# Rescheduling the end of the last chunk: leftover FFN matmuls on the tensor engine and the variance rows on the vector engine

A Trainium2 kernel in raw Bass for eight cores, reviewed for correctness before it was run.

## The reference

~~~python
import numpy as np
import jax
import jax.numpy as jnp
def _softmax(x, axis=-1):
    return jax.nn.softmax(x, axis=axis)
def _gelu(x):
    return jax.nn.gelu(x, approximate=True)
def _silu(x):
    return jax.nn.silu(x)
def _sigmoid(x):
    return jax.nn.sigmoid(x)
def _layernorm(x, axis=-1, eps=1e-5):
    m = jnp.mean(x, axis=axis, keepdims=True)
    v = jnp.var(x, axis=axis, keepdims=True)
    return (x - m) / jnp.sqrt(v + eps)
def _scatter_add(tgt, idx, src, axis=0):
    return tgt.at[idx].add(src)
def _segment_sum(src, seg, n):
    return jax.ops.segment_sum(src, seg, n)
kernel_name = 'mk_seq_postln_d1_jaxref_2048_860b9f'
def setup_inputs(seed: int = 0):
    np.random.seed(seed)
    _w = jnp.asarray
    def _L0_attn_setup():
        import jax, jax.numpy as jnp
        import numpy as np
        D_INNER = 2048
        D_STATE = 16
        DT_RANK = 128
        BATCH = 2
        SEQLEN = 2048
        key = jax.random.key(seed)
        ks = jax.random.split(key, 5)
        x = jax.random.normal(ks[0], (BATCH, SEQLEN, D_INNER), dtype=jnp.float32)
        x_proj_w = jax.random.normal(ks[1], (DT_RANK + 2 * D_STATE, D_INNER), dtype=jnp.float32) * (1.0 / np.sqrt(D_INNER))
        dt_proj_w = jax.random.normal(ks[2], (D_INNER, DT_RANK), dtype=jnp.float32) * (1.0 / np.sqrt(DT_RANK))
        dt_proj_b = jax.random.normal(ks[3], (D_INNER,), dtype=jnp.float32) * 0.1
        a_init = jnp.broadcast_to(jnp.arange(1, D_STATE + 1, dtype=jnp.float32)[None, :], (D_INNER, D_STATE))
        A_log = jnp.log(a_init)
        D_param = jnp.ones((D_INNER,), dtype=jnp.float32)
        return {'x': x, 'x_proj_w': x_proj_w, 'dt_proj_w': dt_proj_w, 'dt_proj_b': dt_proj_b, 'A_log': A_log, 'D_param': D_param}
    _L0_attn_in = _L0_attn_setup()
    def _L0_ffn_setup():
        import jax, jax.numpy as jnp
        import numpy as np
        EPS = 1e-07
        CURVATURE = 1.0
        MAX_NORM_RATIO = 0.99
        B, L, N, K = (4, 2048, 2048, 2048)
        def _ternary_init(key, n, k):
            rand = jax.random.normal(key, (n, k), dtype=jnp.float32)
            threshold = 0.5 * jnp.mean(jnp.abs(rand))
            return jnp.where(rand > threshold, 1.0, jnp.where(rand < -threshold, -1.0, 0.0)).astype(jnp.float32)
        key = jax.random.key(seed)
        kx, kw = jax.random.split(key)
        x = jax.random.normal(kx, (B, L, N), dtype=jnp.float32)
        weight = _ternary_init(kw, N, K)
        scale = jnp.full((K,), 1.0 / np.sqrt(N), dtype=jnp.float32)
        return {'x': x, 'weight': weight, 'scale': scale}
    _L0_ffn_in = _L0_ffn_setup()
    _d = {
        "L0_attn_x": _L0_attn_in["x"],
        "L0_attn_x_proj_w": _L0_attn_in["x_proj_w"],
        "L0_attn_dt_proj_w": _L0_attn_in["dt_proj_w"],
        "L0_attn_dt_proj_b": _L0_attn_in["dt_proj_b"],
        "L0_attn_A_log": _L0_attn_in["A_log"],
        "L0_attn_D_param": _L0_attn_in["D_param"],
        "L0_ffn_weight": _L0_ffn_in["weight"],
        "L0_ffn_scale": _L0_ffn_in["scale"],
    }
    _x0 = _d["L0_attn_x"]
    _d["L0_attn_x"] = jax.random.normal(jax.random.fold_in(jax.random.key(seed), 1), (8, 2048, 2048), dtype=_x0.dtype)
    del _x0
    return _d
def reference(L0_attn_x, L0_attn_x_proj_w, L0_attn_dt_proj_w, L0_attn_dt_proj_b, L0_attn_A_log, L0_attn_D_param, L0_ffn_weight, L0_ffn_scale):
    def _L0_attn_ref(x, x_proj_w, dt_proj_w, dt_proj_b, A_log, D_param):
        import jax, jax.numpy as jnp
        import numpy as np
        D_INNER = 2048
        D_STATE = 16
        DT_RANK = 128
        BATCH = 2
        SEQLEN = 2048
        dt_rank = dt_proj_w.shape[1]
        d_state = A_log.shape[1]
        x_dbl = jnp.einsum('bld,kd->blk', x, x_proj_w)
        delta_un = x_dbl[..., :dt_rank]
        Bm = x_dbl[..., dt_rank:dt_rank + d_state]
        Cm = x_dbl[..., dt_rank + d_state:]
        delta = jax.nn.softplus(jnp.einsum('blr,dr->bld', delta_un, dt_proj_w) + dt_proj_b)
        A = -jnp.exp(A_log)
        delta_a_exp = jnp.exp(jnp.einsum('bld,dn->bldn', delta, A))
        delta_b_x = jnp.einsum('bld,bln,bld->bldn', delta, Bm, x)
        dae_t = jnp.moveaxis(delta_a_exp, 1, 0)
        dbx_t = jnp.moveaxis(delta_b_x, 1, 0)
        C_t = jnp.moveaxis(Cm, 1, 0)
        def step(state, inp):
            dae, dbx, c = inp
            state = dae * state + dbx
            y = jnp.einsum('bdn,bn->bd', state, c)
            return (state, y)
        init = jnp.zeros((x.shape[0], x.shape[2], d_state), dtype=x.dtype)
        _, ys = jax.lax.scan(step, init, (dae_t, dbx_t, C_t))
        y = jnp.moveaxis(ys, 0, 1)
        return y + x * D_param
    def _L0_ffn_ref(x, weight, scale):
        import jax, jax.numpy as jnp
        import numpy as np
        EPS = 1e-07
        CURVATURE = 1.0
        MAX_NORM_RATIO = 0.99
        B, L, N, K = (4, 2048, 2048, 2048)
        def _ternary_init(key, n, k):
            rand = jax.random.normal(key, (n, k), dtype=jnp.float32)
            threshold = 0.5 * jnp.mean(jnp.abs(rand))
            return jnp.where(rand > threshold, 1.0, jnp.where(rand < -threshold, -1.0, 0.0)).astype(jnp.float32)
        sqrt_c = jnp.sqrt(jnp.float32(CURVATURE))
        out = jnp.einsum('bln,nk->blk', x, weight) * scale
        v_norm = jnp.maximum(jnp.linalg.norm(out, axis=-1, keepdims=True), EPS)
        scaled_norm = sqrt_c * v_norm
        out = out * (jnp.tanh(scaled_norm) / (scaled_norm + EPS))
        max_norm = MAX_NORM_RATIO / sqrt_c
        o_norm = jnp.maximum(jnp.linalg.norm(out, axis=-1, keepdims=True), EPS)
        out = out * jnp.minimum(max_norm / o_norm, 1.0)
        return out.astype(x.dtype)
    x = L0_attn_x
    x = _layernorm(x + _L0_attn_ref(x, L0_attn_x_proj_w, L0_attn_dt_proj_w, L0_attn_dt_proj_b, L0_attn_A_log, L0_attn_D_param), axis=-1)
    x = _layernorm(x + _L0_ffn_ref(x, L0_ffn_weight, L0_ffn_scale), axis=-1)
    return x
~~~

## The kernel before

This version passed the check below.

Parts that the change does not touch are left out, as marked.

~~~python
import numpy as np
import ml_dtypes
import concourse.bass as bass
import concourse.mybir as mybir
from concourse.bass_utils import run_bass_kernel_spmd
from contextlib import ExitStack
F32 = mybir.dt.float32
BF16 = mybir.dt.bfloat16
AF = mybir.ActivationFunctionType
ALU = mybir.AluOpType
L = 2048
DM = 2048
NST = 16
TL = 512
NCH = L // TL
NDT = DM // 128
NKT = 16
NTB = TL // 128
NP = NST // 2
STEPS = NDT * NP
NK = NCH * STEPS
NJ = NCH * NDT
EPS_LN = 1e-5
EPS_F = 1e-7
MAXN = 0.99
RD = 1.0 / DM
SEMS = (
# ... lines 28 to 43 left out
TP = (1, 3, 5)
GP = (0, 2, 4, 6, 7)
NTP = len(TP)
LAST = NCH - 1
S_MEAN = 10
S_MROW = 18
S_FFN = 13
S_RT = 13
S_SRR = (48, 52, 56, 60)
S_VAR = 62
S_SEE = (71, 74, 77, 80)
S_V2 = 82
RT_LAST = (120, 121, 121, 123, 123, 125, 125)
S_WR = (100, 103, 106, 109, 112, 115)
S_R2 = (89, 98, 107, 116)
FFN_STEP = 5
S_BC = 90
S_DU = 106
S_XQ = (48, 56, 64, 76)
S_XQ0 = (20, 30, 44, 74)
S_CAST = 4
S_SUM = 14
SUM_GAP = 7
NH = 2
LAG = 7
P_FFN = 72
P_STEP = 3
NR = 26
NG = 5
ROWS = ("m2", "srd", "var", "ve", "epse", "v2r", "v2", "num", "a", "w1", "d",
        "f1", "o", "om", "f2", "ff")
PER_TB = ("nm0", "nm", "mm", "bq")
ROWS_LAST = ("m2", "srd", "var", "ve", "epse", "rs2", "sb", "v2r", "v2",
             "num", "a", "d", "rd", "f1", "o", "om", "ro", "f2", "ff", "ffe",
             "ffs", "mean2", "two", "mm", "q1", "q", "arg", "nmr")
AROWS_LAST = ("lv", "v", "w", "lnq", "rq")
ST_LAG = 3
SRR_LAST = (5, 7, 9, 11)
AROWS = ("lnve", "rs2", "lv", "v", "w", "ld", "rd", "lo", "ro")
# ... lines 83 to 110 left out
PART = partial_tiles()
def part_at(st):
    return min(max(P_STEP * (st - P_FFN), 0), sum(PART))
def part_done(kt):
    return P_FFN - (-sum(PART[:kt + 1]) // P_STEP)
def rest_places():
    sizes = [("r", 40), ("e", 8), ("w0", 16), ("w1", 16), ("d", 128)]
    places, i, at = [], 0, 0
    for kt in range(NKT):
        n = NDT - PART[kt]
        while at + n > sizes[i][1]:
            i, at = i + 1, 0
# ... lines 123 to 125 left out
REST = rest_places()
N_EARLY = sum(where in ("r", "e") for where, at in REST)
# ... lines 128 to 132 left out
class K:
    def build(s):
# ... lines 135 to 150 left out
        with ExitStack() as ctx:
            def sb(name, shape, dt):
                return ctx.enter_context(nc.sbuf_tensor(name, shape, dt))
# ... lines 154 to 200 left out
            pa = ctx.enter_context(nc.psum_tensor("pa", [128, 2048], F32))
            pb = ctx.enter_context(nc.psum_tensor("pb", [128, 2048], F32))
# ... lines 203 to 211 left out
            s.sem = {nm: ctx.enter_context(nc.semaphore(nm)) for nm in SEMS}
# ... lines 213 to 235 left out
    def w_rest_in(s, kt):
        where, at = REST[kt]
        flat = {"r": s.r_b[:, 12:22, :].rearrange("p s t -> p (s t)"),
# ... lines 239 to 241 left out
                "d": s.diagB[:].rearrange("p k b n t -> p (k b n t)")}[where]
        return flat[:, at * 128:(at + NDT - PART[kt]) * 128].rearrange(
            "p (d k) -> p d k", k=128)
    def w_rest(s, kt, dt):
        return s.w_rest_in(kt)[:, dt - PART[kt], :]
    def e_last(s, kt):
        if kt < 2 * NG:
# ... lines 249 to 257 left out
    def sync_program(s, e):
        S = s.sem
# ... lines 260 to 267 left out
        s.sync_ut(e, 1)
        for k in range(NK):
            c, st = divmod(k, STEPS)
            j, p = divmod(k, NP)
# ... lines 272 to 280 left out
            for kt in range(N_EARLY):
                if c == LAST and st == S_WR[kt]:
                    s.load_w_rest(e, kt)
            if k < NK and p - 1 in TP:
                s.sync_ht(e, j, TP.index(p - 1))
            if p == 3 and 2 <= j + 1 < NJ:
# ... lines 287 to 316 left out
    def sync_tokens(s, e, c, st):
        S = s.sem
# ... lines 319 to 331 left out
    def sync_et_last(s, e, kt):
        S = s.sem
# ... lines 334 to 339 left out
    def sync_out(s, e, c, tb):
        S = s.sem
# ... lines 342 to 345 left out
    def sync_ht(s, e, j, w):
        S = s.sem
# ... lines 348 to 355 left out
    def sync_bc(s, e, c):
        S = s.sem
# ... lines 358 to 369 left out
    def sync_crep(s, e, c, p):
        S = s.sem
# ... lines 372 to 379 left out
    def sync_ut(s, e, j):
        S = s.sem
# ... lines 382 to 387 left out
    def transpose_r(s, e, c, i):
        S = s.sem
# ... lines 390 to 395 left out
    def load_w(s, e, g):
        S = s.sem
# ... lines 398 to 400 left out
        if g >= NCH * NKT:
            n = PART[g % NKT]
        if g >= NCH * NKT + 2:
            e.wait_ge(S["part_mm"], g - NCH * NKT - 1)
# ... lines 405 to 409 left out
    def load_w_rest(s, e, kt):
        S = s.sem
# ... lines 412 to 418 left out
        elif where == "d":
            e.wait_ge(S["b_mm"], NK)
        else:
            e.wait_ge(S["part_mm"], NKT - 1 if where == "w0" else NKT)
        e.dma_start(out=s.w_rest_in(kt), in_=s.wbf_d[kt, :, PART[kt]:NDT, :]
                    ).then_inc(S["wr%d" % kt], 16)
    def gpsimd_program(s, e):
        S = s.sem
# ... lines 427 to 438 left out
        s.diag_c(e, 0, 0)
        for k in range(NK):
            c, st = divmod(k, STEPS)
            j, p = divmod(k, NP)
# ... lines 443 to 469 left out
            if hit and hit[0] == LAST - 1:
                s.gpsimd_norm(e, hit[1])
        s.gpsimd_cmul(e, NK - 1)
        for kt in range(N_EARLY, NKT):
            s.load_w_rest(e, kt)
        for kt in range(NKT):
            s.gpsimd_prod(e, kt)
    def gpsimd_prod(s, e, kt):
        S = s.sem
# ... lines 479 to 484 left out
    def gpsimd_x(s, e, c, q):
        S = s.sem
# ... lines 487 to 497 left out
    def tile_u(s, e, j):
        S = s.sem
# ... lines 500 to 507 left out
    def gpsimd_carry(s, e, j):
        S = s.sem
# ... lines 510 to 516 left out
    def gpsimd_cmul(s, e, k):
        S = s.sem
# ... lines 519 to 529 left out
    def diag_b(s, e, c, p, done):
        S = s.sem
# ... lines 532 to 540 left out
    def diag_c(s, e, c, w):
        S = s.sem
# ... lines 543 to 551 left out
    def token_values(s, e, c, st):
        S = s.sem
# ... lines 554 to 563 left out
            after("srd")
            tt(t("var"), t("srd"), t("m2"), ALU.subtract).then_inc(row, 1)
            after("var")
            ts(t("ve"), t("var"), EPS_LN, None, ALU.add).then_inc(row, 1)
            after("ve")
            ts(t("epse"), t("ve"), EPS_LN, None, ALU.mult).then_inc(row, 1)
        if st == S_V2:
            e.wait_ge(S["see"], (c + 1) * NTB)
            e.wait_ge(S["arow"], n_arow(c, "rs2"))
            tt(t("v2r"), t("see"), t("rs2"), ALU.mult).then_inc(row, 1)
            after("v2r")
            ts(t("v2"), t("v2r"), EPS_F * EPS_F, None, ALU.max
               ).then_inc(row, 1)
        if st == S_V2 + 2:
            e.wait_ge(S["arow"], n_arow(c, "w"))
            ts(t("num"), t("w"), -1.0, 1.0, ALU.mult, ALU.add
               ).then_inc(row, 1)
            ts(t("a"), t("v"), EPS_F, None, ALU.add).then_inc(row, 1)
            ts(t("w1"), t("w"), 1.0, None, ALU.add).then_inc(row, 1)
            after("w1")
            tt(t("d"), t("w1"), t("a"), ALU.mult).then_inc(row, 1)
        if st == S_V2 + 4:
            e.wait_ge(S["arow"], n_arow(c, "rd"))
            tt(t("f1"), t("num"), t("rd"), ALU.mult).then_inc(row, 1)
            after("f1")
            tt(t("o"), t("f1"), t("v"), ALU.mult).then_inc(row, 1)
            after("o")
            ts(t("om"), t("o"), EPS_F, None, ALU.max).then_inc(row, 1)
        if st == S_V2 + 6:
            e.wait_ge(S["arow"], n_arow(c, "ro"))
            ts(t("f2"), t("ro"), MAXN, 1.0, ALU.mult, ALU.min
               ).then_inc(row, 1)
            after("f2")
            tt(t("ff"), t("f1"), t("f2"), ALU.mult).then_inc(row, 1)
    def token_mean(s, e, c, tb):
        row = s.sem["row"]
        t = s.t
        tt = e.tensor_tensor
        col = slice(tb, tb + 1)
        e.wait_ge(row, n_row(c, "nm", tb))
        tt(t("mm")[:, col], t("nm")[:, col], t("nm")[:, col], ALU.mult
           ).then_inc(row, 1)
        e.wait_ge(row, n_row(c, "mm", tb))
        tt(t("bq")[:, col], t("epse")[:, col], t("mm")[:, col],
           ALU.subtract).then_inc(row, 1)
    def gpsimd_r2(s, e, c, tb):
        S = s.sem
        t = s.t
        row = S["row"]
        col = slice(tb, tb + 1)
        n = c * NTB + tb
        e.wait_ge(S["fe"], n + 1)
        if c == LAST - 1 and tb > 0:
            e.wait_ge(S["out_p"], tb * 16)
        elif n > 0:
            e.wait_ge(S["out_st"], n * 16)
        e.tensor_tensor(s.r2_b[:], s.eT[:, tb, :], s.rT[:, tb, :], ALU.add
                        ).then_inc(S["r2"], 1)
        e.tensor_scalar(t("nm0")[:, col], t("r2sum")[:, col], -RD, None,
                        ALU.mult).then_inc(row, 1)
        e.wait_ge(row, n_row(c, "nm0", tb))
        e.tensor_tensor(t("nm")[:, col], t("nm0")[:, col],
                        t("mean")[:, col], ALU.subtract).then_inc(row, 1)
        s.token_mean(e, c, tb)
    def gpsimd_norm(s, e, tb):
        S = s.sem
        t = s.t
        col = slice(tb, tb + 1)
        e.wait_ge(S["nmr"], n_a2(LAST - 1, tb))
        e.tensor_scalar(s.r2_b[:], s.r2_b[:], t("rq")[:, col],
                        t("nmr")[:, col], ALU.mult, ALU.add
                        ).then_inc(S["o_ev_p"], 1)
        row = (LAST - 1) * TL + tb * 128
        e.wait_ge(S["o_ev_p"], tb + 1)
        e.dma_start(out=s.out_d[row:row + 128, :], in_=s.r2_b[:]
                    ).then_inc(S["out_p"], 16)
    def tensor_program(s, e):
        S = s.sem
        for dt in range(NDT):
            if dt % 4 == 0:
                e.wait_ge(S["xpw%d" % (dt // 4)], 16)
                e.wait_ge(S["xq%d" % (dt // 4)], 16)
            if dt == 14:
                e.wait_ge(S["xh"], 16)
            s.bc_mm(e, 0, dt)
            s.du_mm(e, 0, dt, s.ps_f(0))
        e.wait_ge(S["dtw_in"], 16)
        e.wait_ge(S["du_ev"], 1)
        s.dpre_mm(e, 0, s.ps_f(1))
        e.wait_ge(S["bc_ev"], 1)
        s.dpre_mm(e, 1, s.ps_m)
        e.wait_ge(S["const_in"], 80)
        e.wait_ge(S["memsets"], 12)
        e.wait_ge(S["diag_d"], NDT)
        for k in range(-1, NK + LAG):
            c, st = divmod(k, STEPS)
            j, p = divmod(k, NP)
            if p == 0 and 2 <= j + 2 < NJ:
                s.tensor_dpre(e, j + 2)
            if 0 <= k + 1 < NK:
                s.tensor_b(e, k + 1)
            if p == 0:
                s.tensor_y(e, k - LAG - 1)
            if p != LAG and (k - LAG) % NP in GP:
                s.tensor_y(e, k - LAG)
            if (k - LAG) % NP in TP:
                s.tensor_yt(e, k - LAG)
            if k >= 0:
                s.tensor_misc(e, k, c, st)
                s.tensor_ffn(e, k, c, st)
            for dt in range(NDT - 1):
                if k == LAST * STEPS + mean_last(dt):
                    s.tensor_mean_last(e, dt)
        s.tensor_rest(e)
    def bc_mm(s, e, c, dt):
        e.matmul(s.ps_bc, s.c_xpw[:, dt, 128:160], s.x_slot(c * NDT + dt),
                 start=(dt == 0), stop=(dt == NDT - 1)
                 ).then_inc(s.sem["bc_mm"], 1)
    def du_mm(s, e, c, dt, out):
        e.matmul(out, s.c_xpw[:, dt, 0:128], s.x_slot(c * NDT + dt),
                 start=(dt == 0), stop=(dt == NDT - 1)
                 ).then_inc(s.sem["du_mm"], 1)
    def dpre_mm(s, e, j, out):
        dt = j % NDT
        e.matmul(out, s.c_dtw[:, dt * 128:(dt + 1) * 128], s.du_b[:],
                 start=True, stop=True).then_inc(s.sem["dpre_mm"], 1)
    def tensor_dpre(s, e, j):
        S = s.sem
        c, dt = divmod(j - 2, NDT)
        e.wait_ge(S["sp_exp"], j)
        if dt == 2 and c > 0:
            e.wait_ge(S["mean_ev"], c)
        if dt == 3 and c > 0:
            e.wait_ge(S["mrow_ev"], c)
        if dt == 12 and c + 1 < NCH:
            e.wait_ge(S["bc_ev"], c + 2)
        if dt == 14 and c + 1 < NCH:
            e.wait_ge(S["du_ev"], c + 2)
        s.dpre_mm(e, j, s.ps_m)
    def tensor_y(s, e, k):
        S = s.sem
        if not 0 <= k < NK:
            return
        j, p = divmod(k, NP)
        if p == 0 and j > 0:
            e.wait_ge(S["r_ev"], j)
        g = gth(k) - 1
        e.wait_ge(S["cmul"], g + 1)
        e.matmul(s.ps_y, s.eye_b[:], s.g[:, g % NG, 0, :], start=(p == 0),
                 stop=False)
        e.matmul(s.ps_y, s.eye_b[:], s.g[:, g % NG, 1, :], start=False,
                 stop=False).then_inc(S["y_mm"], 1)
        if p == NP - 1:
            e.matmul(s.ps_y, s.c_diag[:, j % NDT, :], s.x_slot(j),
                     start=False, stop=True).then_inc(S["d_mm"], 1)
    def tensor_yt(s, e, k):
        S = s.sem
        if not 0 <= k < NK:
            return
        j, p = divmod(k, NP)
        w = TP.index(p)
        e.wait_ge(S["ht%d" % w], (j + 1) * 16)
        if j % NDT == 0:
            e.wait_ge(S["diag_c"], j // NDT * NTP + w + 1)
        for tb in range(NTB):
            for n in range(2):
                mm = e.matmul(s.ps_y[:, tb * 128:(tb + 1) * 128],
                              s.hT[:, w, n * NTB + tb, :],
                              s.diagC[:, w, tb, n, :], start=False,
                              stop=False, skip_group_check=True)
        mm.then_inc(S["yt_mm"], 1)
    def tensor_b(s, e, k):
        S = s.sem
        c = k // STEPS
        j, p = divmod(k, NP)
        if p == 0:
            e.wait_ge(S["ut%d" % (j % 3)], (j // 3 + 1) * 16)
        if j % NDT == 0:
            if c == 0 and p < NH:
                e.wait_ge(S["diag_h"], p + 1)
            else:
                e.wait_ge(S["diag"], c * NP + p + 1 - NH)
        if k >= 2:
            e.wait_ge(S["scan"], k - 1)
        for tb in range(NTB):
            for n in range(2):
                mm = e.matmul(
                    s.ps_b[:, k % 2, n, tb * 128:(tb + 1) * 128],
                    s.uT[:, j % 3, tb, :], s.diagB[:, p, tb, n, :],
                    start=True, stop=True, skip_group_check=True)
            if tb == 0 and c > 0:
# ... lines 755 to 761 left out
    def tensor_misc(s, e, k, c, st):
        S = s.sem
# ... lines 764 to 775 left out
                     skip_group_check=True).then_inc(S["mlo_mm"], 1)
        if 1 <= c < NCH and st == S_MROW:
            e.wait_ge(S["mean_ev"], c)
            e.wait_ge(S["sp_exp"], k // NP + 3)
            s.mrow_mm(e)
        if c + 1 < NCH and S_BC <= st < S_BC + 4:
            if st == S_BC:
                e.wait_ge(S["sp_exp"], k // NP + 3)
                for q in range(4):
                    e.wait_ge(S["xq%d" % q], (c + 2) * 16)
            for dt in range((st - S_BC) * 4, (st - S_BC) * 4 + 4):
                s.bc_mm(e, c + 1, dt)
        if c + 1 < NCH and S_DU <= st < S_DU + 4:
            if st == S_DU:
                e.wait_ge(S["sp_exp"], k // NP + 3)
            for dt in range((st - S_DU) * 4, (st - S_DU) * 4 + 4):
                s.du_mm(e, c + 1, dt, s.ps_m)
    def tensor_ffn(s, e, k, c, st):
        S = s.sem
        if c == 0 and st >= S_SUM and (st - S_SUM) % SUM_GAP == 0:
            g = (st - S_SUM) // SUM_GAP
            if g < NKT:
                if g >= 2:
                    e.wait_ge(S["cw_ev"], g - 1)
                e.wait_ge(S["w1" if g % 2 else "w0"], (g // 2 + 1) * 16)
                for dt in range(NDT):
                    mm = e.matmul(s.ps_f(g)[:, 0:128], s.avg_b[:],
                                  s.w_sl[:, g % 2, dt, :], start=(dt == 0),
                                  stop=(dt == NDT - 1))
                    if dt == NDT - 1:
                        mm.then_inc(S["ffn_mm"], 1)
        if c == 0 and st >= S_SUM + 3 and (st - S_SUM - 3) % SUM_GAP == 0:
            g = (st - S_SUM - 3) // SUM_GAP
            if g < NKT:
                e.wait_ge(S["chi_ev"], g + 1)
                e.matmul(s.ps_f(g)[:, 0:128], s.rnd_b[:], s.cw[:, g, :],
                         start=False, stop=True, skip_group_check=True
                         ).then_inc(S["clo_mm"], 1)
        if c == LAST:
            s.tensor_part(e, st)
        if not 1 <= c < NCH:
            return
        for m in range(ffn_at(st), ffn_at(st + 1)):
            kt, i = divmod(m, NDT + 1)
            g = c * NKT + kt
            if i == 0:
                if g - 2 >= NKT:
                    e.wait_ge(S["e_ev"], g - 2 - NKT + 1)
                else:
                    e.wait_ge(S["cw_ev"], NKT)
                e.wait_ge(S["w1" if g % 2 else "w0"], (g // 2 + 1) * 16)
            if i < NDT:
                e.matmul(s.ps_f(g), s.w_sl[:, g % 2, i, :],
                         s.r_b[:, ((c - 1) * NDT + i) % NR, :],
                         start=(i == 0), stop=False)
                continue
            if kt == 0:
                e.wait_ge(S["mean_ev"], c)
            e.matmul(s.ps_f(g), s.cw[:, kt, :], s.mean_b[:], start=False,
                     stop=True).then_inc(S["ffn_mm"], 1)
    def mrow_mm(s, e):
        for tb in range(NTB):
            e.matmul(s.ps_m[:, tb:tb + 1],
                     s.mean_b[:, tb * 128:(tb + 1) * 128],
                     s.sel_b[:, 0:1], start=True, stop=True,
                     skip_group_check=True).then_inc(s.sem["mrow_mm"], 1)
    def tensor_part(s, e, st):
        S = s.sem
        for m in range(part_at(st), part_at(st + 1)):
            kt = next(q for q in range(NKT) if m < sum(PART[:q + 1]))
            i = m - sum(PART[:kt])
            g = NCH * NKT + kt
            if i == 0:
                if kt < 2:
                    e.wait_ge(S["e_ev"], LAST * NKT - 1 + kt)
                else:
                    e.wait_ge(S["part_ev"], kt - 1)
                e.wait_ge(S["w1" if g % 2 else "w0"], (g // 2 + 1) * 16)
            if i == PART[kt] - 1:
                e.wait_ge(S["r_ev"], LAST * NDT + i + 1)
            mm = e.matmul(s.ps_f(kt), s.w_sl[:, g % 2, i, :],
                          s.r_b[:, (LAST * NDT + i) % NR, :],
                          start=(i == 0), stop=(i == PART[kt] - 1))
            if i == PART[kt] - 1:
                mm.then_inc(S["part_mm"], 1)
    def tensor_mean_last(s, e, dt):
        S = s.sem
        if dt == 0:
            e.wait_ge(S["sp_exp"], NJ)
        e.wait_ge(S["r_ev"], LAST * NDT + dt + 1)
        e.matmul(s.ps_m, s.avg_b[:], s.r_b[:, (LAST * NDT + dt) % NR, :],
                 start=(dt == 0), stop=(dt == NDT - 1)
                 ).then_inc(S["mean_mm"], 1)
    def tensor_rest(s, e):
        S = s.sem
        s.ffn_rest(e, 0, PART[0], NDT - 1)
        s.tensor_mean_last(e, NDT - 1)
        s.ffn_rest(e, 0, NDT - 1, NDT)
        s.ffn_rest(e, 1, PART[1], NDT)
        e.wait_ge(S["mean_ev"], NCH)
        s.ffn_mean(e, 0)
        s.ffn_mean(e, 1)
        s.mrow_mm(e)
        e.wait_ge(S["scan"], NK)
        for kt in range(2, NKT):
            s.ffn_rest(e, kt, PART[kt], NDT)
            s.ffn_mean(e, kt)
            if kt == ST_LAG:
                e.wait_ge(S["mrow_ev"], NCH)
                e.matmul(s.ps_st, s.eye_b[:], s.zero_b[:], start=True,
                         stop=False, skip_group_check=True)
            if kt >= ST_LAG:
                s.sums_mm(e, kt - ST_LAG)
        for kt in range(NKT - ST_LAG, NKT):
            s.sums_mm(e, kt)
    def sums_mm(s, e, kt):
        S = s.sem
        e.wait_ge(S["e_ev_v"], kt + 1)
        for q, ap in enumerate((s.e_last(kt), s.prod[:, kt % 4, :],
                                s.prod[:, 4 + kt % 4, :])):
            if q > 0:
                e.wait_ge(S["sq_l" if q == 1 else "x_l"], kt + 1)
            for tb in range(NTB):
                mm = e.matmul(s.ps_st[:, q * NTB + tb:q * NTB + tb + 1],
                              ap[:, tb * 128:(tb + 1) * 128],
                              s.avg_b[:, 0:1], start=False,
                              stop=(kt == NKT - 1), skip_group_check=True)
        mm.then_inc(S["st_mm"], 1)
    def ffn_rest(s, e, kt, first, end):
        S = s.sem
        if first == PART[kt]:
            if kt < 2:
                e.wait_ge(S["part_ev"], NKT - 1 + kt)
            elif kt >= 6:
                e.wait_ge(S["e_ev_v"], kt - 5)
            e.wait_ge(S["wr%d" % kt], 16)
        for dt in range(first, end):
            e.matmul(s.ps_late(kt), s.w_rest(kt, dt),
                     s.r_b[:, (LAST * NDT + dt) % NR, :],
                     start=(dt == PART[kt]), stop=False)
    def ffn_mean(s, e, kt):
        e.matmul(s.ps_late(kt), s.cw[:, kt, :], s.mean_b[:], start=False,
                 stop=True).then_inc(s.sem["ffn_mm"], 1)
    def scalar_program(s, e):
        S = s.sem
        act = e.activation
        e.wait_ge(S["const_in"], 80)
        act(s.c_A[:], s.c_A[:], AF.Exp).then_inc(S["a_exp"], 1)
        act(s.c_D1[:], s.c_dp[:], AF.Identity, bias=1.0
            ).then_inc(S["d1_add"], 1)
        s.scalar_bc(e, 0)
        e.wait_ge(S["du_mm"], NDT)
        act(s.du_b[:], s.ps_f(0), AF.Copy).then_inc(S["du_ev"], 1)
        s.scalar_sp_exp(e, 0, s.ps_f(1))
        s.scalar_sp_ln(e, 0)
        s.scalar_sp_exp(e, 1, s.ps_m)
        s.scalar_sp_ln(e, 1)
        e.wait_ge(S["a_neg"], 1)
        e.wait_ge(S["memsets"], 12)
        s.scalar_dae(e, 0)
        s.scalar_dae(e, 1)
        for k in range(NK):
            c, st = divmod(k, STEPS)
            j, p = divmod(k, NP)
            if k + 2 < NK:
                s.scalar_dae(e, k + 2)
            if p == 1 and j + 2 < NJ:
                s.scalar_sp_exp(e, j + 2, s.ps_m)
            if p == 2 and j + 2 < NJ:
                s.scalar_sp_ln(e, j + 2)
            if p == 3 and NDT <= j + 2 < NJ:
                s.scalar_first(e, j + 2)
            if p == 1 and 1 <= j <= NJ - NDT:
                s.scalar_state(e, j - 1, 1)
            if p == 5 and j < NJ - NDT:
                s.scalar_state(e, j, 0)
            if p == LAG and 1 <= j <= NJ:
                s.scalar_r(e, j - 1)
            if st == S_BC + 4 and c + 1 < NCH:
                s.scalar_bc(e, c + 1)
            if st == S_DU + 4 and c + 1 < NCH:
                e.wait_ge(S["du_mm"], (c + 2) * NDT)
                e.wait_ge(S["dpre_mm"], (c + 1) * NDT)
                act(s.du_b[:], s.ps_m, AF.Copy).then_inc(S["du_ev"], 1)
            if c == 0 and st >= S_SUM + 2 and (st - S_SUM - 2) % SUM_GAP == 0:
                g = (st - S_SUM - 2) // SUM_GAP
                if g < NKT:
                    e.wait_ge(S["ffn_mm"], g + 1)
                    act(s.cw[:, g, :], s.ps_f(g)[:, 0:128], AF.Copy,
                        scale=s.cw_scl[:, 0:1]).then_inc(S["chi_ev"], 1)
            if c == 0 and st >= S_SUM + 4 and (st - S_SUM - 4) % SUM_GAP == 0:
                g = (st - S_SUM - 4) // SUM_GAP
                if g < NKT:
                    e.wait_ge(S["clo_mm"], g + 1)
# ... lines 970 to 978 left out
    def scalar_last(s, e):
        S = s.sem
        act = e.activation
        t = s.t
        for kt in range(NKT):
            if LAST * STEPS + part_done(kt) >= NK:
                s.scalar_part(e, kt)
        s.scalar_r(e, NJ - 1)
# ... lines 987 to 1016 left out
    def scalar_bc(s, e, c):
        S = s.sem
# ... lines 1019 to 1023 left out
    def scalar_sp_exp(s, e, j, src):
        S = s.sem
# ... lines 1026 to 1032 left out
    def scalar_sp_ln(s, e, j):
        S = s.sem
# ... lines 1035 to 1037 left out
    def scalar_dae(s, e, k):
        S = s.sem
# ... lines 1040 to 1050 left out
    def scalar_first(s, e, j):
        S = s.sem
# ... lines 1053 to 1064 left out
    def scalar_state(s, e, j, half):
        S = s.sem
# ... lines 1067 to 1072 left out
    def scalar_r(s, e, j):
        S = s.sem
# ... lines 1075 to 1081 left out
    def scalar_part(s, e, kt):
        S = s.sem
# ... lines 1084 to 1098 left out
    def scalar_mean(s, e, c):
        S = s.sem
# ... lines 1101 to 1103 left out
    def scalar_mrow(s, e, c):
        S = s.sem
# ... lines 1106 to 1110 left out
    def scalar_srr(s, e, c, tb):
        S = s.sem
# ... lines 1113 to 1124 left out
    def scalar_tokens(s, e, c, st):
        S = s.sem
# ... lines 1127 to 1179 left out
            act(t("rd"), t("ld"), AF.Exp, scale=-1.0).then_inc(S["arow"], 1)
        if st == S_V2 + 5:
            after_row("om")
            act(t("lo"), t("om"), AF.Ln).then_inc(S["arow"], 1)
            after("lo")
            act(t("ro"), t("lo"), AF.Exp, scale=-1.0).then_inc(S["arow"], 1)
    def scalar_r2(s, e, k):
        S = s.sem
        act = e.activation
        t = s.t
        def after_row(c, name, tb=None):
            e.wait_ge(S["row"], n_row(c, name, tb))
        hit = r2_at(k, 0)
        if hit:
            c, tb = hit
            after_row(c, "ff")
            act(s.eT[:, tb, :], s.eT[:, tb, :], AF.Copy,
                scale=t("ff")[:, tb:tb + 1],
                accum_out=t("r2sum")[:, tb:tb + 1]).then_inc(S["fe"], 1)
        if r2_at(k, 3):
            s.scalar_r2sq(e, *r2_at(k, 3))
        if r2_at(k, 4):
            c, tb = r2_at(k, 4)
            col = slice(tb, tb + 1)
            n = n_a2(c, tb)
            after_row(c, "bq", tb)
            e.wait_ge(S["sq"], n)
            act(t("lnq")[:, col], t("r2sq")[:, col], AF.Ln, scale=RD,
                bias=t("bq")[:, col]).then_inc(S["lnq"], 1)
            e.wait_ge(S["lnq"], n)
            act(t("rq")[:, col], t("lnq")[:, col], AF.Exp, scale=-0.5
                ).then_inc(S["rq"], 1)
            e.wait_ge(S["rq"], n)
            act(t("nmr")[:, col], t("nm")[:, col], AF.Copy,
                scale=t("rq")[:, col]).then_inc(S["nmr"], 1)
        hit = r2_at(k, 5)
        if hit and hit[0] < LAST - 1:
            c, tb = hit
            col = slice(tb, tb + 1)
            e.wait_ge(S["nmr"], n_a2(c, tb))
            act(s.r2_b[:], s.r2_b[:], AF.Identity,
                scale=t("rq")[:, col], bias=t("nmr")[:, col]
                ).then_inc(S["o_ev"], 1)
    def scalar_r2sq(s, e, c, tb):
        S = s.sem
        e.wait_ge(S["r2"], c * NTB + tb + 1)
        e.activation(s.eT[:, tb, :], s.r2_b[:], AF.Square,
                     accum_out=s.t("r2sq")[:, tb:tb + 1]
                     ).then_inc(S["sq"], 1)
    def vector_program(s, e):
        S = s.sem
        e.memset(s.dae_x[:, :, 1, 0:1], 0.0).then_inc(S["zero_col"], 1)
        e.memset(s.avg_b[:], RD).then_inc(S["memsets"], 1)
        e.memset(s.zero_b[:], 0.0).then_inc(S["memsets"], 1)
        e.memset(s.sel_b[:], 0.0).then_inc(S["memsets"], 1)
        e.memset(s.cw_scl[:], 0.0).then_inc(S["memsets"], 1)
        e.memset(s.rnd_b[:], 0.0).then_inc(S["memsets"], 1)
        e.wait_ge(S["memsets"], 5)
        e.memset(s.rnd_b[0:1, 32:33], -1.0).then_inc(S["memsets"], 1)
        e.memset(s.rnd_b[0:1, 64:65], RD).then_inc(S["memsets"], 1)
        for q in (0, 32):
            e.memset(s.sel_b[q:q + 1, :], 1.0).then_inc(S["memsets"], 1)
        for q in (0, 32, 64):
            e.memset(s.cw_scl[q:q + 1, :], -float(DM)
                     ).then_inc(S["memsets"], 1)
        e.wait_ge(S["a_exp"], 1)
        e.tensor_scalar(s.c_A[:], s.c_A[:], -1.0, None, ALU.mult
                        ).then_inc(S["a_neg"], 1)
        e.wait_ge(S["const_in"], 80)
        e.wait_ge(S["d1_add"], 1)
        for dt in range(NDT):
            e.tensor_scalar(s.c_diag[:, dt, :], s.eye_b[:],
                            s.c_D1[:, dt:dt + 1], None, ALU.mult
                            ).then_inc(S["diag_d"], 1)
        for p in range(NH):
            s.diag_b(e, 0, p, S["diag_h"])
        for k in range(NK):
            c, st = divmod(k, STEPS)
            s.vector_scan(e, k)
        s.vector_last(e)
    def vector_mean(s, e):
        S = s.sem
        e.wait_ge(S["mhi_ev"], NCH)
        e.tensor_tensor(s.mean_b[32:33, :], s.ps_m[32:33, :],
                        s.mean_b[32:33, :], ALU.subtract
                        ).then_inc(S["mean_ev"], 1)
    def vector_last(s, e):
        S = s.sem
        s.vector_mean(e)
        for kt in range(NKT):
            e.wait_ge(S["ffn_mm"], NCH * NKT + kt + 1)
            e.wait_ge(S["part_ev"], kt + 1)
            e.scalar_tensor_tensor(
                s.e_last(kt), s.ps_late(kt), s.c_scl[:, kt:kt + 1],
                s.part(kt), ALU.mult, ALU.add).then_inc(S["e_ev_v"], 1)
            if kt == 14:
                s.last_variance(e)
        s.last_scale(e)
        s.last_norm(e)
    def last_variance(s, e):
        S = s.sem
        t = s.t
        row = S["row_t"]
        e.wait_ge(S["mrow_ev"], NCH)
        e.tensor_tensor(t("m2"), t("mean"), t("mean"), ALU.mult
                        ).then_inc(row, 1)
        e.wait_ge(S["srr"], NCH * NTB)
        e.tensor_scalar(t("srd"), t("srr"), RD, None, ALU.mult
                        ).then_inc(row, 1)
        e.wait_ge(row, n_last("srd"))
        e.tensor_tensor(t("var"), t("srd"), t("m2"), ALU.subtract
                        ).then_inc(row, 1)
        e.wait_ge(row, n_last("var"))
        e.tensor_scalar(t("ve"), t("var"), EPS_LN, None, ALU.add
                        ).then_inc(row, 1)
        e.wait_ge(row, n_last("ve"))
        e.tensor_scalar(t("epse"), t("ve"), EPS_LN, None, ALU.mult
                        ).then_inc(row, 1)
        e.reciprocal(t("rs2"), t("ve")).then_inc(row, 1)
        e.wait_ge(row, n_last("epse"))
        e.tensor_tensor(t("sb"), t("srd"), t("epse"), ALU.add
                        ).then_inc(row, 1)
    def last_scale(s, e):
        S = s.sem
        t = s.t
        row = S["row_t"]
        ts, tt = e.tensor_scalar, e.tensor_tensor
        see = s.ps_st[:, NTB:2 * NTB]
        e.wait_ge(S["st_mm"], NKT)
        e.scalar_tensor_tensor(t("v2r"), see, float(DM), t("rs2"), ALU.mult,
                               ALU.mult).then_inc(row, 1)
        e.wait_ge(row, n_last("v2r"))
        ts(t("v2"), t("v2r"), EPS_F * EPS_F, None, ALU.max).then_inc(row, 1)
        e.wait_ge(S["arow_l"], AROWS_LAST.index("w") + 1)
        ts(t("num"), t("w"), -1.0, 1.0, ALU.mult, ALU.add).then_inc(row, 1)
        ts(t("a"), t("v"), EPS_F, None, ALU.add).then_inc(row, 1)
        e.wait_ge(row, n_last("a"))
        e.scalar_tensor_tensor(t("d"), t("w"), 1.0, t("a"), ALU.add,
                               ALU.mult).then_inc(row, 1)
        e.wait_ge(row, n_last("d"))
        e.reciprocal(t("rd"), t("d")).then_inc(row, 1)
        e.wait_ge(row, n_last("rd"))
        tt(t("f1"), t("num"), t("rd"), ALU.mult).then_inc(row, 1)
        e.wait_ge(row, n_last("f1"))
        tt(t("o"), t("f1"), t("v"), ALU.mult).then_inc(row, 1)
        e.wait_ge(row, n_last("o"))
        ts(t("om"), t("o"), EPS_F, None, ALU.max).then_inc(row, 1)
        e.wait_ge(row, n_last("om"))
        e.reciprocal(t("ro"), t("om")).then_inc(row, 1)
        e.wait_ge(row, n_last("ro"))
        ts(t("f2"), t("ro"), MAXN, 1.0, ALU.mult, ALU.min).then_inc(row, 1)
        e.wait_ge(row, n_last("f2"))
        tt(t("ff"), t("f1"), t("f2"), ALU.mult).then_inc(row, 1)
    def last_norm(s, e):
        S = s.sem
        t = s.t
        row = S["row_t"]
        tt, stt = e.tensor_tensor, e.scalar_tensor_tensor
        mean_e, see, ser = (s.ps_st[:, q * NTB:(q + 1) * NTB]
                            for q in range(3))
        e.wait_ge(row, n_last("ff"))
        tt(t("ffe"), mean_e, t("ff"), ALU.mult).then_inc(row, 1)
        tt(t("ffs"), see, t("ff"), ALU.mult).then_inc(row, 1)
        e.wait_ge(row, n_last("ffe"))
        tt(t("mean2"), t("ffe"), t("mean"), ALU.add).then_inc(row, 1)
        e.wait_ge(row, n_last("ffs"))
        stt(t("two"), ser, 2.0, t("ffs"), ALU.mult, ALU.add
            ).then_inc(row, 1)
        e.wait_ge(row, n_last("mean2"))
        tt(t("mm"), t("mean2"), t("mean2"), ALU.mult).then_inc(row, 1)
        e.wait_ge(row, n_last("two"))
        tt(t("v2r"), t("two"), t("ff"), ALU.mult).then_inc(row, 1)
        e.wait_ge(row, n_last("q1"))
        tt(t("v2"), t("v2r"), t("sb"), ALU.add).then_inc(row, 1)
        e.wait_ge(row, n_last("q"))
        tt(t("arg"), t("v2"), t("mm"), ALU.subtract).then_inc(row, 1)
        e.wait_ge(S["et_l"], NKT * 16)
        e.wait_ge(S["rt_in"], NJ * 16)
        for i in range(2 * NTB):
            tb, half = divmod(i, 2)
            cols = slice(half * DM // 2, (half + 1) * DM // 2)
            stt(s.r2_late[tb][:, cols], s.eT[:, tb, cols],
                t("ff")[:, tb:tb + 1], s.rT[:, tb, cols], ALU.mult, ALU.add
                ).then_inc(S["s_ev"], 1)
            if i == 0:
                e.wait_ge(S["arow_l"], AROWS_LAST.index("rq") + 1)
                stt(t("nmr"), t("mean2"), -1.0, t("rq"), ALU.mult, ALU.mult
                    ).then_inc(row, 1)
    def vector_scan(s, e, k):
        S = s.sem
        j, p = divmod(k, NP)
# ... lines 1371 to 1385 left out
_NC = None
def kernel(L0_attn_x, L0_attn_x_proj_w, L0_attn_dt_proj_w, L0_attn_dt_proj_b,
# ... lines 1388 to 1408 left out
    if _NC is None:
        _NC = K().build()
# ... lines 1411 to 1422 left out
~~~

## The change

The change shortens the tail after the last scan step. The leftover matmuls of FFN tile 0 move into the drain of the y accumulation, at `k == NK + 4`, where the tensor engine would otherwise wait for the last transposes and C products. Most of tile 1's leftovers run before the final mean matmul, which needs the last r tile. On the vector engine the small variance rows move behind the evacuation of FFN tile 15, so that they no longer delay it.

~~~diff
--- before.py
+++ after.py
@@ -655,8 +655,10 @@
         e.wait_ge(S["const_in"], 80)
         e.wait_ge(S["memsets"], 12)
         e.wait_ge(S["diag_d"], NDT)
         for k in range(-1, NK + LAG):
+            if k == NK + 4:
+                s.ffn_rest(e, 0, PART[0], NDT - 1)
             c, st = divmod(k, STEPS)
             j, p = divmod(k, NP)
             if p == 0 and 2 <= j + 2 < NJ:
                 s.tensor_dpre(e, j + 2)
@@ -867,12 +869,12 @@
                  start=(dt == 0), stop=(dt == NDT - 1)
                  ).then_inc(S["mean_mm"], 1)
     def tensor_rest(s, e):
         S = s.sem
-        s.ffn_rest(e, 0, PART[0], NDT - 1)
+        s.ffn_rest(e, 1, PART[1], NDT - 1)
         s.tensor_mean_last(e, NDT - 1)
         s.ffn_rest(e, 0, NDT - 1, NDT)
-        s.ffn_rest(e, 1, PART[1], NDT)
+        s.ffn_rest(e, 1, NDT - 1, NDT)
         e.wait_ge(S["mean_ev"], NCH)
         s.ffn_mean(e, 0)
         s.ffn_mean(e, 1)
         s.mrow_mm(e)
@@ -1271,9 +1273,9 @@
             e.wait_ge(S["part_ev"], kt + 1)
             e.scalar_tensor_tensor(
                 s.e_last(kt), s.ps_late(kt), s.c_scl[:, kt:kt + 1],
                 s.part(kt), ALU.mult, ALU.add).then_inc(S["e_ev_v"], 1)
-            if kt == 14:
+            if kt == 15:
                 s.last_variance(e)
         s.last_scale(e)
         s.last_norm(e)
     def last_variance(s, e):
~~~

## The check

The check is the build for the chip, then a run in the instruction-level simulator with its race detector on. The run must end, and the outputs must be finite and agree with the reference within bounds. The ways it can end:

A. it passes
B. a data race: two accesses to the same memory (SBUF, PSUM or DRAM) that nothing orders, a PSUM bank conflict among them
C. a semaphore race: a wait that different increments can meet, or an increment or clear that is not ordered with a wait and can change what the wait sees
D. deadlock or hang: instructions wait on each other for ever, whether the build finds the cycle, the simulator stops, or the run times out
E. NaN or inf turns up in an output or on the way
F. wrong values: finite, but they differ from the reference by more than the check allows
G. a read of memory that was never written or still holds another tile's data, or an access out of bounds
H. the build refuses the kernel: no space, an operand or instruction that the hardware rules do not allow, or a check of the builder such as low-precision accumulation
I. the chip stops the program with an error

## The review, before the run

The listing hides `mean_last`, `partial_tiles`, `ps_late`, `scalar_part` and part of `scalar_last`. Conclusions that rest on them are marked.

**1. Vector rows, `rs2` (least trust).** This kernel guards read-after-write on one engine with semaphores. `srd`→`var`, `var`→`ve`, `epse`→`sb`, `a`→`d` and `ff`→`ffe` each have a wait. The `epse` wait is there even though the `rs2` reciprocal sits between producer and consumer.

By `ROWS_LAST`, `row_t` counts m2=1, srd=2, var=3, ve=4, epse=5, rs2=6, sb=7. In `last_variance` the last wait is `n_last("epse")`, which is 5. It covers neither `rs2` nor `sb`.

`last_scale` then waits only on `e.wait_ge(S["st_mm"], NKT)`, and its first instruction reads `t("rs2")`. No wait on `row_t` >= 6 comes before that read.

- **Before:** `rs2` was written after tile 14 and ahead of tile 15's `scalar_tensor_tensor`. That instruction incremented `e_ev_v` to 16, `sums_mm(15)` waited for 16, and its `st_mm` released `last_scale`. The round trip through the tensor engine ordered `rs2` before its reader.
- **After:** tile 15's increment precedes the whole of `last_variance`. `st_mm` can reach 16 while the reciprocal is still in the pipe, so nothing orders the write of `rs2` with the read in `v2r`.

The Trainium skill's VectorE page says the pipeline drain does not make a same-engine read-after-write safe. It also reports that one intervening DVE op removed the stale read on silicon, and `sb` is such an op here. A detector that orders by semaphores would still report the pair. The simulated values would probably be right.

`sb` itself is safe: its reader in `last_norm` follows waits on much higher `row_t` counts.

**2. `ffn_rest(0, PART[0], 15)` at `NK + 4`.** It reads r tiles up to dt=14, which needs `r_ev` >= 63, and `ffn_rest` has no `r_ev` wait. `tensor_part` waits only up to `PART[kt]` tiles. The cover for dt=14 is the wait for `r_ev` >= 63 in `tensor_y(504)`, at tensor step `NK`.

`scalar_r(62)` is issued at scalar step 511. That wait comes before tensor step `NK + 4`, so dt=14 is covered at the new call wherever `mean_last(14)` falls. Where `mean_last(14)` falls cannot be settled from the visible lines.

**3. Deadlock.** The moved call waits for `part_ev` >= 15 and `wr0`.
- All part matmuls are issued by step 127 of the last chunk, since `tensor_part` runs only for `c == LAST`.
- `scalar_last` evacuates remaining parts before `scalar_r(e, NJ - 1)`, so they are not held behind its wait for the last y.
- `scalar_r(62)` needs `d_mm` from tensor step 510, already issued.
- Tile 1 now waits for `part_ev` 16 before the last mean matmul. That evacuation also precedes `scalar_r(63)`.
- `wr0` is loaded from step 100 of the last chunk.

No cycle is visible.

**4. PSUM.** The old order already let tile 0 accumulate before the last r evacuation and during the mean group, so `ps_late(0)` cannot share a bank with `ps_y` or `ps_m`. The wait counts 15 and 16 match parts 14 and 15 leaving `ps_f(0)` and `ps_f(1)`. Splitting tile 1 at dt=15 keeps one `start` at `PART[1]`, and the stop stays in `ffn_mean`.

**5. Buffers.** Early weights occupy r slots 12 to 21. The last chunk's r tiles use (48+dt)%26, that is 22 to 25 and 0 to 11, so they are disjoint. `ffn_mm` for tile 0 still follows every `tensor_y`, so `e_last` cannot overwrite g slots still being read.

**6. Counts and numerics.** Each dt is multiplied once for tiles 0 and 1. `ffn_mm`, `e_ev_v`, `mean_mm` and `row_t` totals are unchanged, and `row_t` order is the same. Dtypes, shapes and operations do not change.

Chances: A 0.20, B 0.70, C 0.02, D 0.04, E 0.005, F 0.015, G 0.01, H 0.005, I 0.005.

Forecast: B

## The result

The version failed with a data race.

~~~text
RaceCondition: Single-core race (core 0)
READ(tok) without proper synchronization with prior op WRITE(tok) which is DVE instruction #567, but this READ is only synchronized with DVE instructions through #566.
Prior Instruction I-19422 : DVE Reciprocal out=[dt.float32@tok_set+64:[[176, 128], [1, 4]]] in=[dt.float32@tok_set+52:[[176, 128], [1, 4]]]  update:S[row_t]++1
Current Instruction I-19426 : DVE TensorScalarPtr out=[dt.float32@tok_set+68:[[176, 128], [1, 4]]] in=[dt.float32@pb_set+4:[[2048, 128], [1, 4]], 2048, dt.float32@tok_set+64:[[176, 128], [1, 4]]] op0=AluOpType.mult reverse0=False op1=AluOpType.mult reverse1=False apply_transpose=False is_tensor_scalar_addr=False is_scalar_tensor_tensor=True is_tensor_tensor_scan=False negate_second_output=False  update:S[row_t]++1
~~~

## The repair

A later version passed the same check. Against the failing version:

~~~diff
--- before.py
+++ after.py
@@ -1301,18 +1301,19 @@
         e.wait_ge(row, n_last("epse"))
         e.tensor_tensor(t("sb"), t("srd"), t("epse"), ALU.add
                         ).then_inc(row, 1)
     def last_scale(s, e):
         S = s.sem
         t = s.t
         row = S["row_t"]
         ts, tt = e.tensor_scalar, e.tensor_tensor
         see = s.ps_st[:, NTB:2 * NTB]
+        e.wait_ge(row, n_last("sb"))
         e.wait_ge(S["st_mm"], NKT)
         e.scalar_tensor_tensor(t("v2r"), see, float(DM), t("rs2"), ALU.mult,
                                ALU.mult).then_inc(row, 1)
         e.wait_ge(row, n_last("v2r"))
         ts(t("v2"), t("v2r"), EPS_F * EPS_F, None, ALU.max).then_inc(row, 1)
         e.wait_ge(S["arow_l"], AROWS_LAST.index("w") + 1)
         ts(t("num"), t("w"), -1.0, 1.0, ALU.mult, ALU.add).then_inc(row, 1)
         ts(t("a"), t("v"), EPS_F, None, ALU.add).then_inc(row, 1)
         e.wait_ge(row, n_last("a"))
~~~

## Why

**The fault.** The change from `if kt == 14:` to `if kt == 15:` puts all of `last_variance` after the last increment of `e_ev_v`. `last_scale` reads `rs2` with no wait of its own for it. It had relied on a path through another engine, and that path no longer passes the write.

**Matching the message to the code.** The prior op is a reciprocal that writes `tok_set+64`. The current op reads `tok_set+64`, the immediate 2048 and `pb_set+4`, with two multiplies. That is `e.scalar_tensor_tensor(t("v2r"), see, float(DM), t("rs2"), ALU.mult,`, so the prior op is `e.reciprocal(t("rs2"), t("ve")).then_inc(row, 1)`.

The instruction numbers fit as well, if each wait is one instruction:
- the reciprocal is I-19422
- the wait for `epse` is 19423
- the `sb` add is 19424
- the wait for `st_mm` is 19425
- the read is I-19426

**Why the reader is covered only through #566.** The visible increments of `row_t` follow the order of `ROWS_LAST`: m2 1, srd 2, var 3, ve 4, epse 5, rs2 6, sb 7. The definition of `n_last` is not printed, but this order makes `n_last("epse")` 5. That wait reaches the `epse` instruction, which stands directly before the reciprocal. So `epse` is #566 and the reciprocal is #567.

The only wait between `sb` and the read is `e.wait_ge(S["st_mm"], NKT)`. It waits for `sums_mm(15)`, which waits for `e_ev_v` at 16, which tile 15's evacuation raises. In the failing version that evacuation precedes every row of `last_variance`, so this path covers nothing newer than `epse`.

**Why the earlier version passed.** There the rows stood after tile 14. Tile 15's evacuation came later on the same engine than the reciprocal, so waiting for its effect through `st_mm` covered the reciprocal too. The order was real, but it came from where the block stood and not from a wait on `rs2`.

**The repair.** The one added line is `e.wait_ge(row, n_last("sb"))` at the head of `last_scale`. It holds the vector engine until `row_t` reaches 7, and so until both `rs2` (6) and `sb` (7) have completed. This creates the missing order and does not merely silence the checker. It cannot block itself, because all seven increments come from instructions earlier in the same stream. A wait for `n_last("rs2")` should be enough for this read (not run).

**What is not to blame.** The repair leaves the tensor-engine edits as they were: `ffn_rest` at `k == NK + 4` and the split of tile 1 in `tensor_rest`. The repaired version passed with them, so they did not cause the failure. `kt == 15` also stays.

**What is not settled.** The message reports one pair. No run shows whether the failing version would have computed right values without the detector. Moving the block back to `kt == 14` with the new tensor order was not run.

## On a chip

Harm on a chip is possible in principle but not shown: a stale `rs2` would put a wrong factor into `v2r`. The Trainium skill's page "VectorE: DVE Perf Modes" reports stale reads between two consecutive Vector ops without a semaphore, and says that one intervening op removed them. Here the `sb` add stands between, so the reported pair may well read correctly, though that measurement did not use these instructions.

## The review in hindsight

The forecast was right, and section 1 named the exact pair. The deciding step was to count `row_t` (epse 5, rs2 6, sb 7), see that the last wait stopped at 5, and then ask what had ordered `rs2` before the change. Following `e_ev_v` to `sums_mm(15)` to `st_mm` showed that the old order went through tile 15's evacuation, which now comes before the write.

Section 2 left one point open, where `mean_last(14)` falls. It rested on lines that are left out, but the wait for `r_ev` >= 63 in `tensor_y(504)` covers r tile 14 at `NK + 4` in any case. The repaired version kept that call and passed, so the check found nothing wrong there.

## What to carry to other kernels

When a block of instructions moves past one that increments a semaphore, list each value the block writes and find the wait that ordered its reader before. An order that ran through another engine and back is lost once the increment comes before the write. A read on the same engine still needs some wait that covers the producer, or an explicit drain: here the last wait on `row_t` reached 5 and the producer was 6. Waiting in the reader for the producer's own count does not rest on a path through another engine, but check that count again after a move: it changes if the order of the increments on that semaphore changes, and the producer must still come before the wait.
